# Compressed interaction network over 39 embedded fields with an MLP scoring head

A Trainium2 kernel in raw Bass, and a series of changes to it. Each change is traced through the code, then its result is given.

The batch of 512 is cut into 16 chunks of 32 samples; GpSimd gathers embedding rows for a chunk, and SP stores them to `scratch` in DRAM and loads them back, replicated over partitions, as `x_rep`, `x_rot` and `x_all`. The vector engine multiplies fields into the five-slot ring `z`, and the tensor engine accumulates the three layers in `acc[0]` to `acc[2]`. Some fields of layers 1 and 2 are split into a high part made by the scalar engine and a low part made by GpSimd or the vector engine, and each of these takes three matmuls. Layer sums are normalised through `ssq`, `norm2` and `r`, the features collect in `h0`, and three dense layers at the end give the scores. Each engine runs its own stream with the first and last chunks peeled from a `Fori` loop, and counted semaphores such as `z_ready`, `z_used`, `scratch_written` and `gather_done` order all sharing.

## The inputs

The reference program's inputs, by name, type and shape:

~~~text
dense_ctx: float32 [512, 16]
ids: int32 [512, 39]
tbl_0: float32 [1250, 16]
tbl_1: float32 [1250, 16]
tbl_2: float32 [125000, 16]
tbl_3: float32 [1250, 16]
tbl_4: float32 [1250, 16]
tbl_5: float32 [125000, 16]
tbl_6: float32 [125000, 16]
tbl_7: float32 [12500, 16]
tbl_8: float32 [125000, 16]
tbl_9: float32 [1000, 16]
tbl_10: float32 [1000, 16]
tbl_11: float32 [125000, 16]
tbl_12: float32 [1000, 16]
tbl_13: float32 [1250, 16]
tbl_14: float32 [1000, 16]
tbl_15: float32 [12500, 16]
tbl_16: float32 [1250, 16]
tbl_17: float32 [125000, 16]
tbl_18: float32 [1000, 16]
tbl_19: float32 [12500, 16]
tbl_20: float32 [12500, 16]
tbl_21: float32 [12500, 16]
tbl_22: float32 [1000, 16]
tbl_23: float32 [12500, 16]
tbl_24: float32 [12500, 16]
tbl_25: float32 [1000, 16]
tbl_26: float32 [12500, 16]
tbl_27: float32 [1000, 16]
tbl_28: float32 [125000, 16]
tbl_29: float32 [1000, 16]
tbl_30: float32 [1000, 16]
tbl_31: float32 [1250, 16]
tbl_32: float32 [1000, 16]
tbl_33: float32 [1250, 16]
tbl_34: float32 [12500, 16]
tbl_35: float32 [1250, 16]
tbl_36: float32 [1250, 16]
tbl_37: float32 [1000, 16]
tbl_38: float32 [12500, 16]
W_top1: float32 [400, 512]
b_top1: float32 [512]
W_top2: float32 [512, 256]
b_top2: float32 [256]
W_top3: float32 [256, 1]
L0_rec_w0: float32 [1521, 128]
L0_rec_w1: float32 [4992, 128]
L0_rec_w2: float32 [4992, 128]
L0_rec_b0: float32 [128]
L0_rec_b1: float32 [128]
L0_rec_b2: float32 [128]
~~~

## The kernel

This version passes the check below.

~~~python
import concourse.bass as bass
import numpy as np
from concourse import mybir
from contextlib import ExitStack
FIELDS = 39
EMB = 16
BATCH = 512
UNITS = 128
TOP1, TOP2 = 512, 256
CB = 32
CHUNKS = BATCH // CB
ROWS = CB * EMB
GATHERS = 10
SLOT_FIELDS = 128 // CB
LAST_SLOTS = FIELDS * CB - (GATHERS - 1) * 128
OFFSETS = (FIELDS + 1) // 2
PER_TILE = 128 // FIELDS
PAIR_TILES = -(-OFFSETS // PER_TILE)
PAIR_ROWS = PER_TILE * FIELDS
LAST_PAIR_ROWS = (OFFSETS - PER_TILE * (PAIR_TILES - 1)) * FIELDS
PAIR_OFFSETS = list(range(1, OFFSETS)) + [0]
GROUP = 3
CIN_GROUPS = [list(range(g, g + GROUP)) for g in range(0, FIELDS, GROUP)]
PAIR_GROUPS = [[0, 1], [2, 3], [4, 5], [6]]
NG, NP = len(CIN_GROUPS), len(PAIR_GROUPS)
ORDER = [(1, i) for i in range(8)] + [(0, 0)] + [(1, i) for i in range(8, NG)] + \
        [(0, i) for i in range(1, NP)] + [(2, i) for i in range(NG)]
LAST_ORDER = [(k, i) for k, i in ORDER if k]
PER_BODY = len(ORDER)
ROT_PLACE = [0, 2, 0, 4]
ROT_TILES = 5
RING = 5
SPLITS_IN_GROUP = [2, 1, 2, 2, 1, 2, 2, 1, 2, 2, 1, 2, 0]
SPLIT_FIELDS = [GROUP * (g + 1) - 1 - n for g in range(NG) for n in reversed(range(SPLITS_IN_GROUP[g]))]
WHOLE_FIELDS = [m for m in range(FIELDS) if m not in SPLIT_FIELDS]
WEIGHT_ORDER = SPLIT_FIELDS + WHOLE_FIELDS
SPLIT = len(SPLIT_FIELDS)
SPLIT_SLOTS = 4
DMA_SCRATCH = 8192
SPLIT_SEQ = [(k, n) for k in (1, 2) for n in range(SPLIT)]
LOW_ON_VECTOR = [n % 5 == 4 for n in range(SPLIT)]
STAGE_TILES = -(-SPLIT * UNITS // ROWS)
assert len(SPLIT_SEQ) % SPLIT_SLOTS == 0
assert PER_BODY % RING == 0 and FIELDS % GROUP == 0
SCRATCH_FIELDS = FIELDS + 5 * SLOT_FIELDS
def cin_kernel(nc, idx_in, base_in, table, ctx_t, w0a, w0b, w1, w2, b0, b1, b2,
               w_top1, b_top1, w_top2, b_top2, w_top3, out):
    f32, f32r, i32 = mybir.dt.float32, mybir.dt.float32r, mybir.dt.int32
    ALU, ACT, AX = mybir.AluOpType, mybir.ActivationFunctionType, mybir.AxisListType
    F32_MAX = float(np.finfo(np.float32).max)
    scratch = nc.dram_tensor("x_scratch", [CHUNKS, SCRATCH_FIELDS * CB, EMB], f32, kind="Internal").ap()
    with ExitStack() as ctx:
        def sb(name, shape, dt=f32):
            return ctx.enter_context(nc.sbuf_tensor(name, shape, dt))
        def pb(name):
            return ctx.enter_context(nc.psum_tensor(name, [128, 512], f32))
        def sem(name):
            return ctx.enter_context(nc.semaphore(name))
        ids_sb = sb("ids_sb", [128, CHUNKS * GATHERS], i32)
        base_sb = sb("base_sb", [128, GATHERS], i32)
        idx = sb("idx", [128, 2, GATHERS], i32)
        gathered = sb("gathered", [128, 2, GATHERS, EMB])
        x_rep = sb("x_rep", [128, ROWS])
        x_rot = sb("x_rot", [128, ROT_TILES, ROWS])
        x_all = sb("x_all", [128, FIELDS, ROWS])
        z = sb("z", [128, RING, GROUP, ROWS])
        h0 = sb("h0", [128, 3 * BATCH])
        ssq = sb("ssq", [128, 3, CB])
        dsum = sb("dsum", [128, 3, CB])
        root = sb("root", [128, 3, CB])
        r = sb("r", [128, 3, CB])
        ra = sb("ra", [128, 3, CB])
        rb = sb("rb", [128, 3, CB])
        rc = sb("rc", [128, 3, CB])
        ones = sb("ones", [128, 128])
        w0_sb = sb("w0_sb", [128, PAIR_TILES, UNITS])
        w_sb = {k: sb(f"w{k}_sb", [128, len(WHOLE_FIELDS), UNITS]) for k in (1, 2)}
        w_hi = {k: sb(f"w{k}_hi", [128, SPLIT, UNITS], f32r) for k in (1, 2)}
        w_lo = {k: sb(f"w{k}_lo", [128, SPLIT, UNITS], f32r) for k in (1, 2)}
        z_hi = sb("z_hi", [128, SPLIT_SLOTS, ROWS], f32r)
        z_lo = sb("z_lo", [128, SPLIT_SLOTS, ROWS], f32r)
        bias = sb("bias", [128, 3])
        top3_sb = sb("top3_sb", [128, TOP2 // 128])
        btop1_sb = sb("btop1_sb", [128, TOP1 // 128])
        btop2_sb = sb("btop2_sb", [128, TOP2 // 128])
        z_tiles = z[:, :, :, :].rearrange("p s j n -> p (s j) n")
        w0b_sb = z_tiles[:, RING * GROUP - 2:RING * GROUP, :].rearrange("p a (b o) -> p (a b) o", o=UNITS)
        w_raw = {k: x_all[:, FIELDS - k * STAGE_TILES:FIELDS - (k - 1) * STAGE_TILES, :]
                 .rearrange("p a (b o) -> p (a b) o", o=UNITS)[:, 0:SPLIT, :] for k in (1, 2)}
        h1 = x_all[:, 0:TOP1 // 128, :]
        h2 = x_all[:, TOP1 // 128:TOP1 // 128 + TOP2 // 128, :]
        y_sb = x_all[0:1, 6, :]
        top1_sb = x_all[:, 7:10, :]
        top1c_sb = x_all[0:EMB, 10, :]
        ctx_sb = x_all[0:EMB, 11, :]
        top2_sb = x_all[:, 12:14, :].rearrange("p a (b n) -> p (a b) n", n=TOP2)
        acc = [pb("acc0"), pb("acc1"), pb("acc2")]
        norm2 = pb("norm2")
        top_ps = [pb(f"top{n}") for n in range(TOP1 // 128)]
        u = [top_ps[0], top_ps[1], norm2]
        t = [top_ps[2][:, :], top_ps[3][:, :], norm2[:, :]]
        ids_loaded = sem("ids_loaded")
        idx_made = sem("idx_made")
        gather_done = sem("gather_done")
        scratch_written = sem("scratch_written")
        pairs_loaded = [sem(f"pairs_loaded{p}") for p in range(NP)]
        fields_loaded = [sem(f"fields_loaded{g}") for g in range(NG)]
        w0_loaded = sem("w0_loaded")
        w0_folded = sem("w0_folded")
        bias_loaded = sem("bias_loaded")
        w_loaded = {1: sem("w1_loaded"), 2: sem("w2_loaded")}
        top_loaded = sem("top_loaded")
        top_bias_loaded = sem("top_bias_loaded")
        w_split_loaded = {k: sem(f"w{k}_split_loaded") for k in (1, 2)}
        w_hi_made = sem("w_hi_made")
        w_lo_made = sem("w_lo_made")
        hi_ready = sem("hi_ready")
        lo_ready_pool = sem("lo_ready_pool")
        lo_ready_vector = sem("lo_ready_vector")
        ones_made = sem("ones_made")
        z_ready = sem("z_ready")
        z_used = sem("z_used")
        scaled = [None, sem("scaled1"), sem("scaled2")]
        biased = [sem(f"biased{k}") for k in range(3)]
        squared = [sem(f"squared{k}") for k in range(3)]
        values_summed = sem("values_summed")
        summed = [sem(f"summed{k}") for k in range(3)]
        norm_done = sem("norm_done")
        root_done = sem("root_done")
        r_step = sem("r_step")
        h_ready = sem("h_ready")
        h1_ps = sem("h1_ps")
        h1_done = sem("h1_done")
        h2_ps = sem("h2_ps")
        h2_done = sem("h2_done")
        y_ps = sem("y_ps")
        y_done = sem("y_done")
        y_stored = sem("y_stored")
        PARTS = [slice(0, BATCH - CB), slice(BATCH - CB, BATCH)]
        PAIR_LOADS = [sum(PER_TILE * g[0] + kk < OFFSETS for kk in range(PER_TILE)) + (PER_TILE if g[0] == 0 else 0)
                      for g in PAIR_GROUPS]
        R_STEPS = 4
        def group_no(body, i):
            return body * PER_BODY + (NP + i)
        def order_of(body):
            return LAST_ORDER if isinstance(body, int) and body == CHUNKS - 1 else ORDER
        def group_at(body, k, i):
            return order_of(body).index((k, i))
        def groups_through(k, chunk):
            if k == 0:
                return NP if isinstance(chunk, int) and chunk == 0 else \
                    group_no(chunk - 1, group_at(0, 0, NP - 1) + 1)
            return group_no(chunk, group_at(chunk, k, (NG if k else NP) - 1) + 1)
        def splits_of(i):
            return [n for n, m in enumerate(SPLIT_FIELDS) if m // GROUP == i]
        def part_slot(k, n):
            return ((k - 1) * SPLIT + n) % SPLIT_SLOTS
        def split_slot_free(c, k, n):
            before = (k - 1) * SPLIT + n - SPLIT_SLOTS
            if before < 0:
                if isinstance(c, int) and c == 0:
                    return None
                c = c - 1
            k, n = SPLIT_SEQ[before]
            return group_no(c, group_at(c, k, SPLIT_FIELDS[n] // GROUP)) + 1
        def low_no(c, k, n):
            same = [m for m in range(SPLIT) if LOW_ON_VECTOR[m] == LOW_ON_VECTOR[n]]
            return c * (2 * len(same)) + (k - 1) * len(same) + same.index(n)
        def split_no(c, k, n):
            return c * (2 * SPLIT) + (k - 1) * SPLIT + n
        def low_part(eng, engine, c, k, n, done):
            m = SPLIT_FIELDS[n]
            slot = (NP + group_at(c, k, m // GROUP)) % RING
            eng.wait_ge(hi_ready, split_no(c, k, n) + 1)
            engine.tensor_tensor(out=z_lo[:, part_slot(k, n), :], in0=z[:, slot, m % GROUP, :],
                                 in1=z_hi[:, part_slot(k, n), :].bitcast(f32), op=ALU.subtract).then_inc(done, 1)
        def values_through(c):
            return (c + 1) * 3 + (0 if isinstance(c, int) and c == CHUNKS - 1 else 1)
        def over_bodies(eng, body):
            body(0, True, False)
            with eng.Fori(1, CHUNKS - 1) as c:
                body(c, False, False)
            body(CHUNKS - 1, False, True)
        block = ctx.enter_context(nc.Block())
        @block.gpsimd
        def _(pool):
            nc.gpsimd.memset(ones[:, :], 1.0).then_inc(ones_made, 1)
            def make_rows(c, parity):
                nc.gpsimd.tensor_tensor(out=idx[:, parity, :], in0=ids_sb[:, bass.ds(c * GATHERS, GATHERS)],
                                        in1=base_sb[:, :], op=ALU.add).then_inc(idx_made, 1)
            def start_chunk(c, parity, last=False):
                if not (isinstance(c, int) and c < 1):
                    pool.wait_ge(gather_done, c * (16 * GATHERS))
                if not (isinstance(c, int) and c < 2):
                    pool.wait_ge(scratch_written, (c - 1) * 48)
                pool.wait_ge(idx_made, c + 1)
                if not last:
                    make_rows(c + 1, 1 - parity)
            def gather(parity, j):
                n = 128 if j < GATHERS - 1 else LAST_SLOTS
                nc.gpsimd.indirect_dma_start(
                    out=gathered[0:n, parity, j, :], out_offset=None, in_=table[:, :],
                    in_offset=bass.IndirectOffsetOnAxis(ap=idx[0:n, parity, j:j + 1], axis=0)
                ).then_inc(gather_done, 16)
            def body(c, parity, more=True, last=False):
                if more:
                    start_chunk(c + 2, parity, last)
                lows = [(k, n) for k, n in SPLIT_SEQ if not LOW_ON_VECTOR[n]]
                every = len(lows) // GATHERS
                for at, (k, n) in enumerate(lows):
                    low_part(pool, nc.gpsimd, c, k, n, lo_ready_pool)
                    if more and at % every == 0 and at // every < GATHERS:
                        gather(parity, at // every)
            pool.wait_ge(ids_loaded, 32)
            make_rows(0, 0)
            for c in range(2):
                start_chunk(c, c)
                for j in range(GATHERS):
                    gather(c, j)
            body(0, 0)
            with pool.Fori(1, CHUNKS - 4, 2) as c:
                body(c, 1)
                body(c + 1, 0)
            body(CHUNKS - 3, 1, True, True)
            body(CHUNKS - 2, 0, False)
            body(CHUNKS - 1, 1, False)
        @block.sync
        def _(sp):
            def store_chunk(c, parity):
                g = gathered[:, parity, :, :]
                dst = scratch[bass.ds(c, 1), :, :].rearrange("c n e -> (c n) e")
                full = (GATHERS - 1) * 128
                sp.dma_start(dst[0:full, :].rearrange("(j p) e -> p j e", p=128),
                             g[:, 0:GATHERS - 1, :]).then_inc(scratch_written, 16)
                sp.dma_start(dst[full:full + LAST_SLOTS, :].rearrange("(j p) e -> p j e", p=LAST_SLOTS),
                             g[0:LAST_SLOTS, GATHERS - 1:GATHERS, :]).then_inc(scratch_written, 16)
                sp.dma_start(dst[FIELDS * CB:SCRATCH_FIELDS * CB, :].rearrange("(j p) e -> p j e", p=128),
                             g[:, 0:5, :]).then_inc(scratch_written, 16)
            def chunk_rows(c):
                return scratch[bass.ds(c, 1), :, :].rearrange("c (m b) e -> (c m) (b e)", b=CB)
            def load_pairs(c, p):
                rows = chunk_rows(c)
                tiles = PAIR_GROUPS[p]
                for kk in range(PER_TILE):
                    at = slice(kk * FIELDS, (kk + 1) * FIELDS)
                    if p == 0:
                        sp.dma_start(x_rep[at, :], rows[0:FIELDS, :]).then_inc(pairs_loaded[p], 16)
                    offsets = [PAIR_OFFSETS[PER_TILE * t + kk] for t in tiles if PER_TILE * t + kk < OFFSETS]
                    if offsets:
                        first = rows[offsets[0]:offsets[0] + FIELDS, :]
                        window = bass.AP(first.tensor, first.offset,
                                         [[ROWS, FIELDS], [PER_TILE * ROWS, len(offsets)], [1, ROWS]])
                        sp.dma_start(x_rot[at, ROT_PLACE[p]:ROT_PLACE[p] + len(offsets), :],
                                     window).then_inc(pairs_loaded[p], 16)
            def load_fields(c, g):
                rows = chunk_rows(c)[g * GROUP:(g + 1) * GROUP, :].rearrange("m n -> (m n)")
                sp.dma_start(x_all[:, g * GROUP:(g + 1) * GROUP, :].rearrange("p m n -> p (m n)"),
                             rows.partition_broadcast(128)).then_inc(fields_loaded[g], 16)
            sp.dma_start(ids_sb[:, :], idx_in).then_inc(ids_loaded, 16)
            sp.dma_start(base_sb[:, :], base_in).then_inc(ids_loaded, 16)
            sp.wait_ge(gather_done, 16 * GATHERS)
            store_chunk(0, 0)
            sp.wait_ge(scratch_written, 48)
            for p in (0, 1, 3):
                load_pairs(0, p)
            sp.wait_ge(z_ready, 1)
            load_pairs(0, 2)
            for g in range(NG):
                if g == (FIELDS - 2 * STAGE_TILES) // GROUP:
                    sp.wait_ge(w_lo_made, 2)
                load_fields(0, g)
            sp.wait_ge(gather_done, 2 * 16 * GATHERS)
            store_chunk(1, 1)
            def next_chunk(c, more, parity=0):
                sp.wait_ge(z_ready, groups_through(0, c))
                sp.wait_ge(scratch_written, c * 48 + 96)
                for p in (0, 1, 3):
                    load_pairs(c + 1, p)
                sp.wait_ge(z_ready, group_no(c, group_at(c, 0, 0) + 1))
                load_pairs(c + 1, 2)
                for g in range(NG):
                    sp.wait_ge(z_ready, group_no(c, group_at(c, 2, g) + 1))
                    load_fields(c + 1, g)
                if more:
                    sp.wait_ge(gather_done, (c + 3) * (16 * GATHERS))
                    store_chunk(c + 2, parity)
            next_chunk(0, True)
            with sp.Fori(1, CHUNKS - 3, 2) as c:
                next_chunk(c, True, 1)
                next_chunk(c + 1, True, 0)
            next_chunk(CHUNKS - 3, True, 1)
            next_chunk(CHUNKS - 2, False)
            sp.wait_ge(z_ready, group_no(CHUNKS - 1, group_at(CHUNKS - 1, 2, 4) + 1))
            sp.dma_start(top1_sb, w_top1[0:3 * 128, :].rearrange("(k p) n -> p k n", p=128)).then_inc(top_loaded, 16)
            sp.dma_start(top1c_sb, w_top1[3 * 128:3 * 128 + EMB, :]).then_inc(top_loaded, 16)
            sp.dma_start(ctx_sb, ctx_t).then_inc(top_loaded, 16)
            sp.dma_start(top2_sb, w_top2.rearrange("(k p) n -> p k n", p=128)).then_inc(top_loaded, 16)
            sp.wait_ge(y_done, 1)
            sp.dma_start(out, y_sb[:, :]).then_inc(y_stored, 16)
            sp.wait_ge(y_stored, 16)
        @block.scalar
        def _(act):
            act.dma_start(w0_sb[0:PAIR_ROWS, :, :], w0a).then_inc(w0_loaded, 16)
            act.dma_start(w0b_sb[0:PAIR_ROWS, 0:PAIR_TILES, :], w0b).then_inc(w0_loaded, 16)
            for k, b in enumerate((b0, b1, b2)):
                act.dma_start(bias[:, k:k + 1], b).then_inc(bias_loaded, 16)
            for k, w in ((1, w1), (2, w2)):
                act.dma_start(w_raw[k], w[:, 0:SPLIT, :]).then_inc(w_split_loaded[k], 16)
            act.dma_start(w_sb[1][:, :, :], w1[:, SPLIT:FIELDS, :]).then_inc(w_loaded[1], 16)
            for k in (1, 2):
                act.wait_ge(w_split_loaded[k], 16)
                nc.scalar.activation(w_hi[k][:, :, :], w_raw[k], ACT.Copy).then_inc(w_hi_made, 1)
            act.wait_ge(pairs_loaded[1], PAIR_LOADS[1] * 16)
            act.dma_start(w_sb[2][:, :, :], w2[:, SPLIT:FIELDS, :]).then_inc(w_loaded[2], 16)
            act.dma_start(top3_sb[:, :], w_top3).then_inc(top_bias_loaded, 16)
            act.dma_start(btop1_sb[:, :], b_top1).then_inc(top_bias_loaded, 16)
            act.dma_start(btop2_sb[:, :], b_top2).then_inc(top_bias_loaded, 16)
            act.wait_ge(bias_loaded, 48)
            def layer_sums(k):
                return acc[0][:, :] if k == 0 else u[k][:, :]
            def add_bias(k, c):
                if k == 0:
                    act.wait_ge(z_used, groups_through(0, c))
                else:
                    act.wait_ge(scaled[k], c + 1)
                nc.scalar.activation(t[k], layer_sums(k), ACT.Identity, bias=bias[:, k:k + 1]).then_inc(biased[k], 1)
            def square(k, c):
                if k == 0 and not (isinstance(c, int) and c == 0):
                    act.wait_ge(summed[0], c)
                if k == 2:
                    act.wait_ge(values_summed, values_through(c))
                    nc.scalar.activation(u[2][:, :], t[2], ACT.Square).then_inc(squared[2], 1)
                else:
                    nc.scalar.activation(u[k][:, :], layer_sums(k), ACT.Square,
                                         bias=bias[:, k:k + 1]).then_inc(squared[k], 1)
            def finish(k, c):
                add_bias(k, c)
                square(k, c)
            def roots(n, ks):
                act.wait_ge(norm_done, n + 1)
                if not (isinstance(n, int) and n == 0):
                    act.wait_ge(r_step, n * R_STEPS)
                nc.scalar.activation(root[:, ks[0]:ks[-1] + 1, :],
                                     norm2[:, ks[0] * CB:(ks[-1] + 1) * CB].rearrange("p (k b) -> p k b", b=CB),
                                     ACT.Sqrt).then_inc(root_done, 1)
            def highs(c, k, i):
                for n in splits_of(i):
                    free = split_slot_free(c, k, n)
                    if free is not None:
                        act.wait_ge(z_used, free)
                    act.wait_ge(z_ready, group_no(c, group_at(c, k, i)) + 1)
                    slot = (NP + group_at(c, k, i)) % RING
                    nc.scalar.activation(z_hi[:, part_slot(k, n), :], z[:, slot, SPLIT_FIELDS[n] % GROUP, :],
                                         ACT.Copy).then_inc(hi_ready, 1)
            def body(c, first, last):
                for i in range(NG):
                    highs(c, 1, i)
                    if i == 3 and not first:
                        add_bias(2, c - 1)
                    if i == 4 and not first:
                        square(2, c - 1)
                finish(1, c)
                for i in range(NG):
                    highs(c, 2, i)
                    if i == 1 and not last:
                        finish(0, c + 1)
                    if i == 8:
                        roots(c + 1, [k for k in range(3) if not (k == 0 and last) and not (k == 2 and first)])
            finish(0, 0)
            roots(0, [0])
            over_bodies(act, body)
            finish(2, CHUNKS - 1)
            roots(CHUNKS + 1, [2])
            act.wait_ge(top_bias_loaded, 3 * 16)
            def relu1(part):
                for n in range(TOP1 // 128):
                    act.wait_ge(h1_ps, part * (TOP1 // 128) + n + 1)
                    nc.scalar.activation(h1[:, n, PARTS[part]], top_ps[n][:, PARTS[part]], ACT.Relu,
                                         bias=btop1_sb[:, n:n + 1]).then_inc(h1_done, 1)
            def relu2(part):
                for n in range(TOP2 // 128):
                    act.wait_ge(h2_ps, part * (TOP2 // 128) + n + 1)
                    nc.scalar.activation(h2[:, n, PARTS[part]], acc[n][:, PARTS[part]], ACT.Relu,
                                         bias=btop2_sb[:, n:n + 1]).then_inc(h2_done, 1)
            relu1(0)
            relu1(1)
            relu2(0)
            relu2(1)
            act.wait_ge(y_ps, 1)
            nc.scalar.copy(y_sb[:, :], acc[2][0:1, :]).then_inc(y_done, 1)
        @block.tensor
        def _(pe):
            def use_group(c, i, k, tiles, chunk):
                g = group_no(c, i)
                slot = (NP + i) % RING
                total = PAIR_TILES if k == 0 else FIELDS
                if tiles[0] == 0 and not (isinstance(chunk, int) and chunk == 0):
                    pe.wait_ge(squared[0] if k == 0 else scaled[k], chunk)
                pe.wait_ge(z_ready, g + 1)
                splits = splits_of(tiles[0] // GROUP) if k else []
                for j, tile in enumerate(tiles[:len(tiles) - len(splits)]):
                    rows = 128 if k else (LAST_PAIR_ROWS if tile == PAIR_TILES - 1 else PAIR_ROWS)
                    w = w_sb[k][:, WHOLE_FIELDS.index(tile), :] if k else w0_sb[0:rows, tile, :]
                    mm = nc.tensor.matmul(acc[k][:, :], w, z[0:rows, slot, j, :],
                                          start=(tile == 0), stop=(tile == total - 1))
                for n in splits:
                    pe.wait_ge(lo_ready_vector if LOW_ON_VECTOR[n] else lo_ready_pool, low_no(c, k, n) + 1)
                    for w, x in ((w_lo, z_hi), (w_hi, z_hi), (w_hi, z_lo)):
                        mm = nc.tensor.matmul(acc[k][:, :], w[k][:, n, :], x[:, part_slot(k, n), :],
                                              start=False, stop=(x is z_lo and SPLIT_FIELDS[n] == FIELDS - 1))
                mm.then_inc(z_used, 1)
            def norms(n, ks, chunks):
                for k, ch in zip(ks, chunks):
                    pe.wait_ge(summed[k], ch + 1)
                if not (isinstance(n, int) and n == 0):
                    pe.wait_ge(r_step, n * R_STEPS)
                nc.tensor.matmul(norm2[:, ks[0] * CB:(ks[-1] + 1) * CB], ones[:, :],
                                 ssq[:, ks[0]:ks[-1] + 1, :].rearrange("p k b -> p (k b)"),
                                 start=True, stop=True).then_inc(norm_done, 1)
            def body(c, first, last):
                if first:
                    pe.wait_ge(w_loaded[1], 16)
                    pe.wait_ge(w_lo_made, 1)
                for at, (k, i) in enumerate(order_of(c)):
                    if first and (k, i) == (2, 0):
                        pe.wait_ge(w_loaded[2], 16)
                        pe.wait_ge(w_lo_made, 2)
                    use_group(c, at, k, (CIN_GROUPS if k else PAIR_GROUPS)[i], c if k else c + 1)
                    if (k, i) == (2, 5):
                        ks = [k for k in range(3) if not (k == 0 and last) and not (k == 2 and first)]
                        norms(c + 1, ks, [c + 1 - k for k in ks])
            pe.wait_ge(w0_folded, 2)
            pe.wait_ge(ones_made, 1)
            for i, tiles in enumerate(PAIR_GROUPS):
                use_group(0, i - NP, 0, tiles, 0)
            norms(0, [0], [0])
            over_bodies(pe, body)
            pe.wait_ge(top_loaded, 4 * 16)
            pe.wait_ge(top_bias_loaded, 3 * 16)
            N1, N2 = TOP1 // 128, TOP2 // 128
            feats = [(top1c_sb, ctx_sb)] + \
                    [(top1_sb[:, k, :], h0[:, k * BATCH:(k + 1) * BATCH]) for k in range(3)]
            def top1(part, k):
                w, x = feats[k]
                for n in range(N1):
                    if part and k == 0:
                        pe.wait_ge(h1_done, n + 1)
                    mm = nc.tensor.matmul(top_ps[n][:, PARTS[part]], w[:, n * 128:(n + 1) * 128],
                                          x[:, PARTS[part]], start=(k == 0), stop=(k == 3))
                    if k == 3:
                        mm.then_inc(h1_ps, 1)
            def top2(part):
                for k in range(N1):
                    pe.wait_ge(h1_done, part * N1 + k + 1)
                    if part and k == 0:
                        pe.wait_ge(h2_done, N2)
                    for n in range(N2):
                        mm = nc.tensor.matmul(acc[n][:, PARTS[part]], top2_sb[:, k, n * 128:(n + 1) * 128],
                                              h1[:, k, PARTS[part]], start=(k == 0), stop=(k == N1 - 1))
                        if k == N1 - 1:
                            mm.then_inc(h2_ps, 1)
            def top3(part):
                for k in range(N2):
                    pe.wait_ge(h2_done, part * N2 + k + 1)
                    mm = nc.tensor.matmul(acc[2][0:1, PARTS[part]], top3_sb[:, k:k + 1], h2[:, k, PARTS[part]],
                                          start=(k == 0), stop=(k == N2 - 1))
                return mm
            pe.wait_ge(h_ready, CHUNKS + 1)
            for k in range(2):
                top1(0, k)
            norms(CHUNKS + 1, [2], [CHUNKS - 1])
            for k in range(2, 4):
                top1(0, k)
            pe.wait_ge(h_ready, CHUNKS + 2)
            for k in range(4):
                top1(1, k)
            top2(0)
            top2(1)
            top3(0)
            top3(1).then_inc(y_ps, 1)
        @block.vector
        def _(dve):
            def make_group(c, i, k, tiles, chunk):
                g = group_no(c, i)
                slot = (NP + i) % RING
                n = len(tiles)
                if not (isinstance(g, int) and g < RING):
                    dve.wait_ge(z_used, g + 1 - RING)
                if k == 0:
                    p = PAIR_GROUPS.index(tiles)
                    dve.wait_ge(pairs_loaded[p], (chunk + 1) * (PAIR_LOADS[p] * 16))
                    rows = LAST_PAIR_ROWS if tiles[-1] == PAIR_TILES - 1 else PAIR_ROWS
                    a = x_rep[0:rows, :]
                    b = x_rot[0:rows, ROT_PLACE[p]:ROT_PLACE[p] + n, :]
                else:
                    if k == 1:
                        dve.wait_ge(fields_loaded[tiles[0] // GROUP], (chunk + 1) * 16)
                    if tiles[0] == 0:
                        dve.wait_ge(biased[k - 1], chunk + 1)
                    rows = 128
                    a = t[k - 1]
                    b = x_all[:, tiles[0]:tiles[0] + n, :]
                nc.vector.tensor_tensor(out=z[0:rows, slot, 0:n, :], in0=a.unsqueeze(1).to_broadcast([rows, n, ROWS]),
                                        in1=b, op=ALU.mult).then_inc(z_ready, 1)
            def weights_low(k):
                dve.wait_ge(w_hi_made, k)
                nc.vector.tensor_tensor(out=w_lo[k][:, :, :], in0=w_raw[k], in1=w_hi[k][:, :, :].bitcast(f32),
                                        op=ALU.subtract).then_inc(w_lo_made, 1)
            def lows(c, k, i):
                for n in splits_of(i):
                    if LOW_ON_VECTOR[n]:
                        low_part(dve, nc.vector, c, k, n, lo_ready_vector)
            def scale(k, c, n):
                dve.wait_ge(z_used, groups_through(k, c))
                dve.wait_ge(r_step, n * R_STEPS)
                nc.vector.tensor_tensor(
                    out=u[k][:, :].rearrange("p (b e) -> p b e", e=EMB),
                    in0=acc[k][:, :].rearrange("p (b e) -> p b e", e=EMB),
                    in1=r[:, k - 1, :].unsqueeze(2).to_broadcast([128, CB, EMB]), op=ALU.mult).then_inc(scaled[k], 1)
            def sum_values(k, c):
                dve.wait_ge(biased[k], c + 1)
                nc.vector.tensor_reduce(dsum[:, k, :], t[k].rearrange("p (b e) -> p b e", e=EMB),
                                        AX.X, ALU.add).then_inc(values_summed, 1)
            def sum_squares(k, c):
                dve.wait_ge(squared[k], c + 1)
                nc.vector.tensor_reduce(ssq[:, k, :], u[k][:, :].rearrange("p (b e) -> p b e", e=EMB),
                                        AX.X, ALU.add).then_inc(summed[k], 1)
            def reciprocals(n, ks):
                s = slice(ks[0], ks[-1] + 1)
                sq = norm2[:, ks[0] * CB:(ks[-1] + 1) * CB].rearrange("p (k b) -> p k b", b=CB)
                dve.wait_ge(root_done, n + 1)
                nc.vector.reciprocal(ra[:, s, :], root[:, s, :]).then_inc(r_step, 1)
                dve.wait_ge(r_step, n * R_STEPS + 1)
                nc.vector.scalar_tensor_tensor(out=rb[:, s, :], in0=sq, scalar=F32_MAX, in1=ra[:, s, :],
                                               op0=ALU.min, op1=ALU.mult).then_inc(r_step, 1)
                dve.wait_ge(r_step, n * R_STEPS + 2)
                nc.vector.scalar_tensor_tensor(out=rc[:, s, :], in0=rb[:, s, :], scalar=-0.5, in1=ra[:, s, :],
                                               op0=ALU.mult, op1=ALU.mult).then_inc(r_step, 1)
                dve.wait_ge(r_step, n * R_STEPS + 3)
                nc.vector.scalar_tensor_tensor(out=r[:, s, :], in0=rc[:, s, :], scalar=1.5, in1=ra[:, s, :],
                                               op0=ALU.add, op1=ALU.mult).then_inc(r_step, 1)
                dve.wait_ge(r_step, n * R_STEPS + 4)
                k0 = ks[0]
                feats = h0[:, bass.ds(n * CB + k0 * (BATCH - CB), (len(ks) - 1) * (BATCH - CB) + CB)]
                feats = bass.AP(feats.tensor, feats.offset, [feats.ap[0], [BATCH - CB, len(ks)], [1, CB]])
                nc.vector.tensor_tensor(out=feats, in0=r[:, s, :], in1=dsum[:, s, :], op=ALU.mult).then_inc(h_ready, 1)
            def body(c, first, last):
                ks = [k for k in range(3) if not (k == 0 and last) and not (k == 2 and first)]
                for at, (k, i) in enumerate(order_of(c)):
                    if (k, i) == (2, 0):
                        scale(1, c, c + 1)
                    make_group(c, at, k, (CIN_GROUPS if k else PAIR_GROUPS)[i], c if k else c + 1)
                    if k:
                        lows(c, k, i - 1)
                        if i == NG - 1:
                            lows(c, k, i)
                    if (k, i) == (1, 3) and not first:
                        scale(2, c - 1, c + 1)
                    if (k, i) == (1, 4) and not first:
                        sum_values(2, c - 1)
                    if (k, i) == (1, 6) and not first:
                        sum_squares(2, c - 1)
                    if (k, i) == (2, 1):
                        sum_values(1, c)
                        sum_squares(1, c)
                    if (k, i) == (2, 3) and not last:
                        sum_values(0, c + 1)
                        sum_squares(0, c + 1)
                    if (k, i) == (2, 10):
                        reciprocals(c + 1, ks)
            dve.wait_ge(w0_loaded, 32)
            full = slice(0, PAIR_TILES - 1)
            nc.vector.tensor_tensor(out=w0_sb[0:PAIR_ROWS, full, :], in0=w0_sb[0:PAIR_ROWS, full, :],
                                    in1=w0b_sb[0:PAIR_ROWS, full, :], op=ALU.add).then_inc(w0_folded, 1)
            nc.vector.tensor_tensor(out=w0_sb[0:FIELDS, PAIR_TILES - 1, :], in0=w0_sb[0:FIELDS, PAIR_TILES - 1, :],
                                    in1=w0b_sb[0:FIELDS, PAIR_TILES - 1, :], op=ALU.add).then_inc(w0_folded, 1)
            dve.wait_ge(w0_folded, 2)
            weights_low(1)
            weights_low(2)
            for i, tiles in enumerate(PAIR_GROUPS):
                make_group(0, i - NP, 0, tiles, 0)
            sum_values(0, 0)
            sum_squares(0, 0)
            reciprocals(0, [0])
            over_bodies(dve, body)
            scale(2, CHUNKS - 1, CHUNKS + 1)
            sum_values(2, CHUNKS - 1)
            sum_squares(2, CHUNKS - 1)
            reciprocals(CHUNKS + 1, [2])
def kernel(**inputs):
    import concourse.bacc as bacc
    from concourse.bass_utils import run_bass_kernel_spmd
    def lay(a):
        return np.ascontiguousarray(a)
    tables = [np.asarray(inputs[f"tbl_{f}"]) for f in range(FIELDS)]
    starts = np.concatenate([[0], np.cumsum([a.shape[0] for a in tables])])[:FIELDS].astype(np.int32)
    slot_fields = GATHERS * SLOT_FIELDS
    def slots(a):
        a = a.reshape(CHUNKS, CB, FIELDS).transpose(0, 2, 1)
        a = np.concatenate([a, np.zeros((CHUNKS, slot_fields - FIELDS, CB), a.dtype)], axis=1)
        a = a.reshape(CHUNKS, GATHERS, SLOT_FIELDS * CB)
        return lay(a.transpose(2, 0, 1).reshape(128, CHUNKS * GATHERS))
    order_a = np.zeros((PAIR_ROWS, PAIR_TILES), np.int64)
    order_b = np.zeros((PAIR_ROWS, PAIR_TILES), np.int64)
    for n, k in enumerate(PAIR_OFFSETS):
        for i in range(FIELDS):
            j = (i + k) % FIELDS
            at = (n % PER_TILE * FIELDS + i, n // PER_TILE)
            order_a[at], order_b[at] = i * FIELDS + j, j * FIELDS + i
    w0 = np.asarray(inputs["L0_rec_w0"])
    def fields_first(w):
        return lay(w.reshape(FIELDS, UNITS, UNITS).transpose(1, 0, 2)[:, WEIGHT_ORDER, :])
    arrays = {
        "ids": slots(np.asarray(inputs["ids"])),
        "bases": lay(slots(np.broadcast_to(starts, (BATCH, FIELDS)))[:, 0:GATHERS]),
        "table": lay(np.concatenate(tables, axis=0)),
        "ctx_t": lay(np.asarray(inputs["dense_ctx"]).T),
        "w0a": lay(w0[order_a]),
        "w0b": lay(w0[order_b]),
        "w1": fields_first(np.asarray(inputs["L0_rec_w1"])),
        "w2": fields_first(np.asarray(inputs["L0_rec_w2"])),
        "b0": lay(np.asarray(inputs["L0_rec_b0"]).reshape(UNITS, 1)),
        "b1": lay(np.asarray(inputs["L0_rec_b1"]).reshape(UNITS, 1)),
        "b2": lay(np.asarray(inputs["L0_rec_b2"]).reshape(UNITS, 1)),
        "w_top1": lay(inputs["W_top1"]),
        "b_top1": lay(np.asarray(inputs["b_top1"]).reshape(TOP1 // 128, 128).T),
        "w_top2": lay(inputs["W_top2"]),
        "b_top2": lay(np.asarray(inputs["b_top2"]).reshape(TOP2 // 128, 128).T),
        "w_top3": lay(np.asarray(inputs["W_top3"]).reshape(TOP2 // 128, 128).T),
    }
    nc = bacc.Bacc("TRN2", target_bir_lowering=False, num_devices=1, dynamic_dma_scratch_size=DMA_SCRATCH)
    args = [nc.dram_tensor(f"in_{name}", a.shape, mybir.dt.from_np(a.dtype), kind="ExternalInput").ap()
            for name, a in arrays.items()]
    args.append(nc.dram_tensor("scores", (1, BATCH), mybir.dt.float32, kind="ExternalOutput").ap())
    cin_kernel(nc, *args)
    got = run_bass_kernel_spmd(nc, [{f"in_{name}": a for name, a in arrays.items()}], core_ids=[0])
    return got.results[0]["scores"].reshape(BATCH, 1)
~~~

## The check

Each version is built for the chip and then run in the instruction-level simulator with its race detector on. The run must end, and the outputs must be finite and agree with the reference within bounds. A version can fail by a data race (a PSUM bank conflict among them), a semaphore race, a deadlock, NaN or inf, wrong values, a read of memory that it has not written, or a refusal by the build. The simulator fills memory that was never written with NaN and refuses most reads of bytes that still belong to an earlier tile.

## Change 1, to the kernel above

~~~diff
--- before.py
+++ after.py
@@ -30,7 +30,7 @@
 ROT_PLACE = [0, 2, 0, 4]
 ROT_TILES = 5
 RING = 5
-SPLITS_IN_GROUP = [2, 1, 2, 2, 1, 2, 2, 1, 2, 2, 1, 2, 0]
+SPLITS_IN_GROUP = [2, 2, 2, 2, 2, 2, 2, 2, 2, 2, 2, 2, 0]
 SPLIT_FIELDS = [GROUP * (g + 1) - 1 - n for g in range(NG) for n in reversed(range(SPLITS_IN_GROUP[g]))]
 WHOLE_FIELDS = [m for m in range(FIELDS) if m not in SPLIT_FIELDS]
 WEIGHT_ORDER = SPLIT_FIELDS + WHOLE_FIELDS
@@ -38,7 +38,7 @@
 SPLIT_SLOTS = 4
 DMA_SCRATCH = 8192
 SPLIT_SEQ = [(k, n) for k in (1, 2) for n in range(SPLIT)]
-LOW_ON_VECTOR = [n % 5 == 4 for n in range(SPLIT)]
+LOW_ON_VECTOR = [n % 4 == 3 for n in range(SPLIT)]
 STAGE_TILES = -(-SPLIT * UNITS // ROWS)
 assert len(SPLIT_SEQ) % SPLIT_SLOTS == 0
 assert PER_BODY % RING == 0 and FIELDS % GROUP == 0
@@ -272,8 +272,8 @@
             sp.wait_ge(gather_done, 2 * 16 * GATHERS)
             store_chunk(1, 1)
             def next_chunk(c, more, parity=0):
+                sp.wait_ge(scratch_written, (c + 2) * 48)
                 sp.wait_ge(z_ready, groups_through(0, c))
-                sp.wait_ge(scratch_written, c * 48 + 96)
                 for p in (0, 1, 3):
                     load_pairs(c + 1, p)
                 sp.wait_ge(z_ready, group_no(c, group_at(c, 0, 0) + 1))
~~~

The change raises the split fields from 20 to 24, puts every fourth low part on the vector engine, and moves the `scratch_written` wait in `next_chunk` ahead of the `z_ready` wait. Two things are to be checked: whether `load_fields` writes no tile of the larger `w_raw` staging before `weights_low` has read it, and whether all buffers, with `w_hi` and `w_lo` grown, fit in SBUF.

With `SPLIT` at 24 the staged weights are 24 × 128 = 3,072 columns, so `STAGE_TILES` is 6. `w_raw[2]` is tiles 27 to 32 of `x_all` and `w_raw[1]` tiles 33 to 38. The first chunk's loop meets `sp.wait_ge(w_lo_made, 2)` at g = 27 // 3 = 9, and groups 0 to 8 write only tiles 0 to 26. `weights_low(k)` itself waits for `w_hi_made`, so a count of 2 follows the scalar engine's reads as well. No staged tile is overwritten before its readers are done.

The weights take 1,024 × 15 + 2,048 × 24 = 64,512 bytes per partition and the other tensors 154,276. With `DMA_SCRATCH` the sum is 226,980. The Trainium skill, page "SBUF — State Buffer", gives 224 KiB, 229,376 bytes, so everything fits.

On entry to `next_chunk(c)` SP has issued the stores of chunks 0 to c + 1, 48 increments each. `(c + 2) * 48` is that full count and still precedes every load, so moving the wait changes no ordering.

Verdict: it passes the check.

Result: the version passed the check.

## Change 2, on top of change 1

This one passes the check and is taken as given; a later change starts from it.

~~~diff
--- before.py
+++ after.py
@@ -238,10 +238,10 @@
                              g[:, 0:5, :]).then_inc(scratch_written, 16)
             def chunk_rows(c):
                 return scratch[bass.ds(c, 1), :, :].rearrange("c (m b) e -> (c m) (b e)", b=CB)
-            def load_pairs(c, p):
+            def load_pairs(c, p, parts=range(PER_TILE)):
                 rows = chunk_rows(c)
                 tiles = PAIR_GROUPS[p]
-                for kk in range(PER_TILE):
+                for kk in parts:
                     at = slice(kk * FIELDS, (kk + 1) * FIELDS)
                     if p == 0:
                         sp.dma_start(x_rep[at, :], rows[0:FIELDS, :]).then_inc(pairs_loaded[p], 16)
@@ -272,8 +272,8 @@
             sp.wait_ge(gather_done, 2 * 16 * GATHERS)
             store_chunk(1, 1)
             def next_chunk(c, more, parity=0):
-                sp.wait_ge(scratch_written, (c + 2) * 48)
                 sp.wait_ge(z_ready, groups_through(0, c))
+                sp.wait_ge(scratch_written, c * 48 + 96)
                 for p in (0, 1, 3):
                     load_pairs(c + 1, p)
                 sp.wait_ge(z_ready, group_no(c, group_at(c, 0, 0) + 1))
~~~

## Change 3, on top of change 2

~~~diff
--- before.py
+++ after.py
@@ -273,17 +273,20 @@
             store_chunk(1, 1)
             def next_chunk(c, more, parity=0):
                 sp.wait_ge(z_ready, groups_through(0, c))
-                sp.wait_ge(scratch_written, c * 48 + 96)
                 for p in (0, 1, 3):
                     load_pairs(c + 1, p)
+                if more:
+                    sp.wait_ge(gather_done, (c + 3) * (16 * GATHERS))
+                    store_chunk(c + 2, parity)
                 sp.wait_ge(z_ready, group_no(c, group_at(c, 0, 0) + 1))
-                load_pairs(c + 1, 2)
+                load_pairs(c + 1, 2, [0])
+                if more:
+                    sp.wait_ge(scratch_written, (c + 3) * 48)
+                load_pairs(c + 1, 2, [1, 2])
                 for g in range(NG):
                     sp.wait_ge(z_ready, group_no(c, group_at(c, 2, g) + 1))
                     load_fields(c + 1, g)
-                if more:
-                    sp.wait_ge(gather_done, (c + 3) * (16 * GATHERS))
-                    store_chunk(c + 2, parity)
+            sp.wait_ge(scratch_written, 2 * 48)
             next_chunk(0, True)
             with sp.Fori(1, CHUNKS - 3, 2) as c:
                 next_chunk(c, True, 1)
~~~

The change moves `store_chunk(c + 2, parity)` ahead of the pair group 2 loads, splits those loads in two, and relocates the `scratch_written` waits. Two things are to be checked: whether the `scratch_written` waits cover chunk `c + 1` before each `next_chunk` reads it, and whether `gather_done` can reach `(c + 3) * (16 * GATHERS)` without vector work that needs the later `pairs_loaded[2]` increments.

`sp.wait_ge(scratch_written, 2 * 48)` precedes `next_chunk(0, True)` and covers chunk 1. Inside call c, `sp.wait_ge(scratch_written, (c + 3) * 48)` covers the store of chunk c + 2, which the next call reads. The rows are in `scratch` before each read.

In `next_chunk(0, True)` SP now waits for `gather_done` at 3 × 160 = 480 before any load of pair group 2. GpSimd's `body(0, 0)` has 36 low parts and issues a gather after the first and then after every third one from there. Layer 1 supplies 18, hence six gathers, and `gather_done` stands at 320 + 96 = 416. The seventh gather follows the low part (2, 0), which needs `hi_ready` at 25.

The scalar engine has made the 24 high parts of layer 1 and next runs `finish(1, c)`, which awaits `scaled[1]` at 1. The vector engine issues `scale(1, c, c + 1)` only at (2, 0), after group (0, 2). That group awaits `pairs_loaded[2]` at 96, which stays below 96 until SP issues `load_pairs(c + 1, 2, [0])` and its companion. SP is still behind `gather_done`, so the circle is closed.

Verdict: it deadlocks.

Result: the version deadlocked.

~~~text
DeadlockException: Deadlock detected!
simulate(): machine quiescent with 21 timeline(s) still parked — deadlock:
  Core 0: SP waits for PL, PL waits for ACT, ACT waits for DVE, DVE waits for SP.
  The program has branches, so an instruction said to be still to come may never run.
  Core 0: SP is stuck at I-924 (DMACopy, kernel.py:233): gather_done (Sem102) is 416 and must be >= 480. PL I-182 (DMACopy, kernel.py:201) would add 16, but comes 2 instructions after I-179, where PL is stuck; 33 more instructions would add to it.
  Core 0: PL is stuck at I-179 (TensorTensor, kernel.py:175): hi_ready (Sem132) is 24 and must be >= 25. ACT I-1514 (Activation, kernel.py:356) would add 1, but comes 3 instructions after I-1510
~~~

## Change 4, on top of change 1

~~~diff
--- before.py
+++ after.py
@@ -30,7 +30,7 @@
 ROT_PLACE = [0, 2, 0, 4]
 ROT_TILES = 5
 RING = 5
-SPLITS_IN_GROUP = [2, 2, 2, 2, 2, 2, 2, 2, 2, 2, 2, 2, 0]
+SPLITS_IN_GROUP = [2, 2, 2, 2, 2, 2, 2, 2, 2, 2, 2, 2, 2]
 SPLIT_FIELDS = [GROUP * (g + 1) - 1 - n for g in range(NG) for n in reversed(range(SPLITS_IN_GROUP[g]))]
 WHOLE_FIELDS = [m for m in range(FIELDS) if m not in SPLIT_FIELDS]
 WEIGHT_ORDER = SPLIT_FIELDS + WHOLE_FIELDS
@@ -272,8 +272,8 @@
             sp.wait_ge(gather_done, 2 * 16 * GATHERS)
             store_chunk(1, 1)
             def next_chunk(c, more, parity=0):
-                sp.wait_ge(scratch_written, (c + 2) * 48)
                 sp.wait_ge(z_ready, groups_through(0, c))
+                sp.wait_ge(scratch_written, c * 48 + 96)
                 for p in (0, 1, 3):
                     load_pairs(c + 1, p)
                 sp.wait_ge(z_ready, group_no(c, group_at(c, 0, 0) + 1))
~~~

The change splits two fields in the last group as well, for 26 in all, and puts the `scratch_written` wait in `next_chunk` after the `z_ready` wait. Two things are to be checked: whether the larger `w_hi` and `w_lo` fit in SBUF beside the other buffers, and whether `highs`, `lows` and `use_group` complete the last group's split products before `scale` reads `acc[k]`.

Thirteen whole fields and 26 split ones take 1,024 × 13 + 2,048 × 26 = 66,560 bytes per partition for weights, and the other tensors take 154,276. Adding `DMA_SCRATCH`, 8,192, gives 229,028 of 229,376 bytes. The bytes left exceed the 124 that rounding the six small tensors up to 32 bytes would use. The buffers fit. `STAGE_TILES` becomes 7, so the staged weights begin at tile 25, and the `w_lo_made` wait at g = 25 // 3 = 8 precedes group 8, the first to write into them.

Group 12 now holds splits 24 and 25, fields 37 and 38. Neither index is 3 modulo 4, so GpSimd makes both low parts, the nineteenth and twentieth of its layer. `highs(c, 1, 12)` precedes `finish(1, c)`, so the scalar engine does not wait for `scaled[1]` before supplying them. `use_group` awaits `lo_ready_pool` for each and puts `z_used` on the last of the six split matmuls, the one with `stop` for field 38. The Trainium skill, page "TensorE: Matmul & The Clock Gate", states that matmuls complete in program order. In a regular body group (1, 12) is number 30c + 17 and `scale` awaits 30c + 18, so `acc[k]` is complete when read. The `scratch_written` wait still precedes every load.

Verdict: it passes the check.

Result: the version passed the check.

## Change 5, on top of change 4

~~~diff
--- before.py
+++ after.py
@@ -30,7 +30,7 @@
 ROT_PLACE = [0, 2, 0, 4]
 ROT_TILES = 5
 RING = 5
-SPLITS_IN_GROUP = [2, 2, 2, 2, 2, 2, 2, 2, 2, 2, 2, 2, 2]
+SPLITS_IN_GROUP = [2, 1, 2, 2, 1, 2, 2, 1, 2, 2, 1, 2, 0]
 SPLIT_FIELDS = [GROUP * (g + 1) - 1 - n for g in range(NG) for n in reversed(range(SPLITS_IN_GROUP[g]))]
 WHOLE_FIELDS = [m for m in range(FIELDS) if m not in SPLIT_FIELDS]
 WEIGHT_ORDER = SPLIT_FIELDS + WHOLE_FIELDS
~~~

The change returns `SPLITS_IN_GROUP` to the 20-field pattern and keeps every fourth low part on the vector engine. Two things are to be checked: whether `low_no` gives the counts that `lo_ready_vector` and `lo_ready_pool` reach under this pairing, and whether the pool's `body` still issues all `GATHERS` gathers per chunk from its shorter list of low parts.

With 20 splits, `LOW_ON_VECTOR` selects n = 3, 7, 11, 15 and 19, leaving 15 per layer to GpSimd. `low_no` therefore counts `c * 10` plus 5 per earlier layer for the vector engine, and `c * 30` plus 15 for GpSimd. `lows` walks the groups in ascending order and `SPLIT_SEQ` lists n in ascending order, so the increments arrive in the order of `same.index(n)`. `use_group` awaits `low_no(c, k, n) + 1`, exactly the count after that part. The slot `part_slot(k, n)` is n % 4, since 20 is a multiple of 4. A low part is written only after `hi_ready`, and the scalar engine raises that after `split_slot_free` has released the slot. Counts and slots agree.

GpSimd's list has 2 × 15 = 30 parts, so `every` is 30 // 10 = 3. Gathers follow positions 0, 3, 6 and so on to 27, with `at // every` running from 0 to 9. All ten are issued, `gather_done` gains 160 per chunk, and that matches SP's `(c + 3) * (16 * GATHERS)`.

Verdict: it passes the check.

Result: the version passed the check.

## Change 6, on top of change 4

~~~diff
--- before.py
+++ after.py
@@ -30,7 +30,7 @@
 ROT_PLACE = [0, 2, 0, 4]
 ROT_TILES = 5
 RING = 5
-SPLITS_IN_GROUP = [2, 2, 2, 2, 2, 2, 2, 2, 2, 2, 2, 2, 2]
+SPLITS_IN_GROUP = [2, 2, 2, 2, 2, 2, 2, 2, 2, 2, 2, 2, 0]
 SPLIT_FIELDS = [GROUP * (g + 1) - 1 - n for g in range(NG) for n in reversed(range(SPLITS_IN_GROUP[g]))]
 WHOLE_FIELDS = [m for m in range(FIELDS) if m not in SPLIT_FIELDS]
 WEIGHT_ORDER = SPLIT_FIELDS + WHOLE_FIELDS
@@ -61,10 +61,11 @@
         idx = sb("idx", [128, 2, GATHERS], i32)
         gathered = sb("gathered", [128, 2, GATHERS, EMB])
         x_rep = sb("x_rep", [128, ROWS])
-        x_rot = sb("x_rot", [128, ROT_TILES, ROWS])
+        x_rot = sb("x_rot", [128, PAIR_TILES, ROWS])
         x_all = sb("x_all", [128, FIELDS, ROWS])
         z = sb("z", [128, RING, GROUP, ROWS])
-        h0 = sb("h0", [128, 3 * BATCH])
+        ht = sb("ht", [128, 4, ROWS])
+        h0 = ht[:, 0:3, :].rearrange("p k n -> p (k n)")
         ssq = sb("ssq", [128, 3, CB])
         dsum = sb("dsum", [128, 3, CB])
         root = sb("root", [128, 3, CB])
@@ -98,7 +99,7 @@
         norm2 = pb("norm2")
         top_ps = [pb(f"top{n}") for n in range(TOP1 // 128)]
         u = [top_ps[0], top_ps[1], norm2]
-        t = [top_ps[2][:, :], top_ps[3][:, :], norm2[:, :]]
+        t = [top_ps[2][:, :], top_ps[3][:, :], ht[:, 3, :]]
         ids_loaded = sem("ids_loaded")
         idx_made = sem("idx_made")
         gather_done = sem("gather_done")
~~~

The change returns to 24 split fields, widens `x_rot` to `PAIR_TILES` tiles, and replaces `h0` by `ht`, whose fourth row becomes `t[2]` in place of `norm2`. Two things are to be checked: whether all SBUF buffers fit per partition beside the `DMA_SCRATCH` reservation, and whether `biased[2]` and `values_summed` still order every write and read of `ht[:, 3, :]` and `norm2`.

Tensors are allocated in the order of the `sb` calls. `x_rot` at `PAIR_TILES` is 7 × 2,048 = 14,336 bytes per partition, 4,096 more than before, and `ht` is 8,192 where `h0` took 6,144. Dropping two split fields gives back only 2,048. From `ids_sb` through `z_hi` the sizes add up to 216,696 bytes, of which `x_all` is 79,872, `z` 30,720 and the weights of layers 1 and 2 64,512. With the 8,192 of `DMA_SCRATCH` this reaches 224,888 of the 229,376 bytes of a partition. That leaves at most 4,488, and the next call, `z_lo = sb("z_lo", [128, SPLIT_SLOTS, ROWS], f32r)`, asks for 4 × 2,048 = 8,192. It cannot be placed.

The ordering of the fourth row is intact. `sum_values(2, c)` reads `ht[:, 3, :]` after `biased[2]`, `square` reads it and overwrites `norm2` only after `values_summed`, and the `norms` matmul waits for `summed[2]`. None of that is reached, since allocation precedes every instruction and the kernel cannot be built.

Verdict: the build refuses it.

Result: the version was refused by the build.

~~~text
AssertionError: ran out of SBUF while allocating tensor z_lo (dt.float32r[128, 4, 512]); need 8192B, have 4288B (base=225056, top=229344)
  line 636, in kernel: cin_kernel(nc, *args)
  line 82, in cin_kernel: z_lo = sb("z_lo", [128, SPLIT_SLOTS, ROWS], f32r)
  line 54, in sb: return ctx.enter_context(nc.sbuf_tensor(name, shape, dt))
~~~
